# A change to a kernel

A Trainium2 kernel in raw Bass. Each change is traced through the code before it is run; then its result is given, and at the end why.

## The inputs

The reference program's inputs, by name, type and shape:

~~~text
L0_attn_hidden_states: float32 [2, 512, 256]
L0_attn_Wq: float32 [256, 256]
L0_attn_Wk: float32 [256, 64]
L0_attn_Wv: float32 [256, 64]
L0_attn_Wo: float32 [256, 256]
L0_ffn_w_gate_up: float32 [2048, 256]
L0_ffn_w_down: float32 [256, 1024]
L1_attn_W_in: float32 [768, 256]
L1_attn_b_in: float32 [768]
L1_attn_W_out: float32 [256, 256]
L1_attn_b_out: float32 [256]
L1_ffn_router_w: float32 [256, 8]
L1_ffn_gate_w: float32 [8, 256, 512]
L1_ffn_up_w: float32 [8, 256, 512]
L1_ffn_down_w: float32 [8, 512, 256]
~~~

## The kernel

This version passes the check below. Parts that the changes do not touch are left out, as marked.

~~~python
from contextlib import ExitStack
import numpy as np
import concourse.bass as bass
from concourse import mybir
ALU = mybir.AluOpType
ACT = mybir.ActivationFunctionType
F32 = mybir.dt.float32
BF16 = mybir.dt.bfloat16
I32 = mybir.dt.int32
AX = mybir.AxisListType.X
P = 128
B, S, D = 2, 512, 256
TOK = B * S
NT = TOK // P
TB = S // P
KD = D // P
HEADS, KVH, HD = 16, 4, 16
GR = HEADS // KVH
QKH = HEADS + KVH
INTER = 1024
NI = INTER // P
# ... lines 22 to 28 left out
KS = NSTACK * HD
# ... lines 30 to 37 left out
UNITS = B * KVH
STEPS = UNITS * TB
ROT = D // 2
def const_columns():
    widths = [("ident", P), ("before", P), ("ones", P), ("cos0", TB * 8), ("sin0e", TB * 4), ("sin0o", TB * 4),
              ("cos1", TB * ROT), ("sin1e", TB * ROT // 2), ("sin1o", TB * ROT // 2),
              ("desc", E), ("full", NT), ("lower", E * E), ("tile_id", MT), ("token", NT)]
    at, out = 0, {}
    for name, w in widths:
        out[name] = (at, w)
        at += w
    return out, at
def constants():
    cols, width = const_columns()
    c = np.zeros((P, width), np.float32)
    def put(name, a):
        lo, w = cols[name]
        c[:, lo:lo + w] = np.asarray(a, np.float32).reshape(-1, w) if np.asarray(a).size != w else np.ravel(a)
# ... lines 56 to 64 left out
    a = angles(HD // 2)
    put("cos0", np.repeat(np.cos(a), 2, axis=-1).reshape(P, -1))
    put("sin0e", -np.sin(a).reshape(P, -1))
    put("sin0o", np.sin(a).reshape(P, -1))
# ... lines 69 to 76 left out
    put("tile_id", np.arange(MT))
    put("token", p[:, None] + P * np.arange(NT)[None, :])
    return c
def empty_row():
# ... lines 81 to 86 stand in the diff
        for i in range(NI):
            fill += [("gate", b * NI + i, k) for k in range(KD)] + [("up", b * NI + i, k) for k in range(KD)]
        for j in range(TB):
            fill += [("down", b * TB + j, i) for i in range(NI)]
    cost = {"gate": 2, "up": 2, "down": 1}
# ... lines 92 to 118 stand in the diff
        for _ in range(n):
            f = fill.pop(0)
            spent += cost[f[0]]
            plan.append(f)
    early(2 * KD)
    plan += [("stack_T", 0, c) for c in (8, 0, 1, 9, 2, 3, 4, 5, 6, 7)]
    for m in range(16):
        plan.append(("score", m))
        if m % 2:
            early(1)
    plan += [("max_parts", 0)]
    early(1)
# ... lines 131 to 174 stand in the diff
    return {0: [("norm", 0)], 1: [("sum", 0)], 3: [("branch", 0)], 4: [("branch", 1)], 5: [("branch", 2)], 6: [("branch", 3)]}.get(i, [])
def two_gated_blocks(nc, x_in, wqkv_in, wo_in, wgu_in, wdn_in, win_in, bin_in, wout_in, bout_in,
                     router_in, experts_in, const_in, empty_in, out):
    cols, cwidth = const_columns()
    plan = attention_plan()
# ... lines 180 to 182 left out
    with ExitStack() as ctx:
        def sb(name, shape, dt=F32):
            return ctx.enter_context(nc.sbuf_tensor(name, shape, dt))
# ... lines 186 to 217 left out
        def slot_row(i, lo=0, hi=RW):
# ... lines 219 to 222 left out
        def const(name):
            lo, w = cols[name]
            return cst[:, lo:lo + w]
# ... lines 226 to 231 left out
        wo = wl0[:, 768:1280].rearrange("p (k n) -> p k n", k=KD)
        at = [0]
        def in_experts(words):
            at[0] += words
            assert at[0] <= E * EW
            return Wm[:, at[0] - words:at[0]]
        qs = in_experts(8192).bitcast(BF16).rearrange("p (b h s) -> p b h s", b=B, h=HEADS)
        ks = in_experts(2048).bitcast(BF16).rearrange("p (b h s) -> p b h s", b=B, h=KVH)
        hT = in_experts(NI * S).rearrange("p (i s) -> p i s", i=NI)
        qk = in_experts(NT * QKH * HD).rearrange("p (j n) -> p j n", j=NT)
        vaug = in_experts(NT * KVH * VW).rearrange("p (j g c) -> p j g c", j=NT, g=KVH)
# ... lines 243 to 246 left out
        late_expert = at[0] // EW
        stack_words = in_experts(TB * QKH * KS // 2)
        stack = stack_words.bitcast(BF16).rearrange("p (n c) -> p n c", c=KS)
        probs = Sa[:, 0:4096].rearrange("p (a h s) -> p a h s", a=2, h=GR)
        wgu = Sa[:, 4096:8192].rearrange("p (k n) -> p k n", k=KD)
        wdn = Sa[:, 8192:10240].rearrange("p (i n) -> p i n", i=NI)
        rot_a = gx[:, 0:5, :].rearrange("p a b -> p (a b)")
        qkv1 = (stack_words[:, 0:TB * 3 * D].rearrange("p (j n) -> p j n", j=TB), Sa[:, 0:TB * 3 * D].rearrange("p (j n) -> p j n", j=TB))
# ... lines 255 to 260 left out
        wsc = Sa[:, 9216:10240].rearrange("p (b k n) -> p b k n", b=B, k=KD)
# ... lines 262 to 264 left out
        ps = ctx.enter_context(nc.psum_tensor("ps", [P, 8, 512], F32))
        misc = ps[:, 5, :]
        miscb = misc.bitcast(BF16)
        x_in_s = [sem(f"x_loaded{b}") for b in range(B)]
        names = ("acol_psum acol_ready act_step attn_T_ready branch_free branch_psum branch_ready const_loaded "
# ... lines 270 to 276 stand in the diff
                 "wqkv_loaded wsc_ready x1_part xnT_psum xnT_ready xsT_ready xs_T y_ready ").split()
        s = {n: sem(n) for n in names}
        row_sem = [sem(f"max_rows_moved{a}") for a in range(2)]
# ... lines 280 to 285 left out
        def score_at(m):
            u, r = divmod(m, 16)
            return u // KVH, u % KVH, r // TB, r % TB
        bank_use = {}
        uses = {6: 0, 7: 0}
        misc_use = {}
        end_bank = {("attn_T", B - 1, 1): 2, ("wo", B - 1, 0): 0, ("wo", B - 1, 1): 1, ("rows_T", B - 1, 0): 0, ("rows_T", B - 1, 1): 1,
                    ("logits", B - 1): 2}
        end_use = {it: n for n, it in enumerate(end_bank)}
        for it in plan:
            if it in end_bank:
                continue
            if it[0] in ("gate", "up") and it[2] == 0:
# ... lines 299 to 301 left out
            elif it[0] in ("max_rows", "heads_norm", "attn_T", "wo", "rows_T", "logits") or it[:2] == ("stack_T", 1):
# ... lines 303 to 306 left out
            bank_use[it[:2]] = (b_, uses[b_])
# ... lines 308 to 312 left out
        def qkv1_bank(j):
            lo = 6 if j % 2 == 0 else 3
            return ps[:, lo:lo + 2, :]
        free_sem = {6: s["gate_free"], 7: s["up_free"]}
        stack_order = [it[2] for it in plan if it[:2] == ("stack_T", 0)]
# ... lines 318 to 322 left out
        def tiles_from(eng, n_tiles, i, tile, drain):
            if i == MT:
                drain(i)
                return
            with eng.If(n_tiles > i):
                tile(i)
# ... lines 329 to 334 stand in the diff
            sp.dma_start(cst[:, 0:early_c], const_in[:, 0:early_c]).then_inc(s["const_loaded"], 16)
            sp.dma_start(wqkv, wqkv_in).then_inc(s["wqkv_loaded"], 16)
            sp.dma_start(x[:, TB:NT, :], x_in[:, TB:NT, :]).then_inc(x_in_s[1], 16)
            sp.dma_start(wgu, wgu_in).then_inc(s["wgu_loaded"], 16)
            sp.dma_start(wdn, wdn_in).then_inc(s["wdn_loaded"], 16)
            sp.dma_start(wo, wo_in).then_inc(s["wo_loaded"], 16)
# ... lines 341 to 343 left out
            sp.dma_start(xs_dram.rearrange("(i p) d -> p i d", p=P),
                         empty_in.rearrange("p (o d) -> p o d", o=1).to_broadcast([P, MT, RW])).then_inc(s["slots_emptied"], 16)
            for u in range(UNITS):
                b, g = divmod(u, KVH)
                sp.wait_ge(s["misc_free"], misc_use[("max_rows", u)] + 1)
                for part in range(SPLIT):
                    sp.dma_start(qs[KS + part:KS + part + 1, b, GR * g:GR * g + GR, :],
                                 mrow[GR * part:GR * part + GR, u % 2, :]).then_inc(row_sem[u % 2], 16)
# ... lines 352 to 356 left out
            sp.wait_ge(s["wo_ready"], B * TB // 2)
            for e in range(E):
                if e == late_expert:
                    sp.wait_ge(s["qT_psum"], KD)
# ... lines 361 to 363 left out
                if e == FIRST_EXPERTS - 1:
                    sp.wait_ge(s["scattered"], 16 * NT)
                    sp.wait_ge(s["qkv1_psum"], NT)
# ... lines 367 to 385 left out
            for q in range(NT // 2):
                sp.wait_ge(s["out_ready"], q + 1)
# ... lines 388 to 391 left out
        def _(pool):
            nc.gpsimd.memset(vaug[:, :, :, HD:VW], 0.0).then_inc(s["vone"], 1)
            pool.wait_ge(s["vone"], 1)
# ... lines 395 to 400 stand in the diff
                                        ).then_inc(s["kv_ready"], 1)
            key_times_value(0)
            pool.wait_ge(s["slots"], 1)
# ... lines 404 to 423 left out
            for q in range(NT // 2):
# ... lines 425 to 427 left out
                nc.gpsimd.tensor_tensor(ya[:, 2 * q:2 * q + 2, :], yg[:, 2 * q:2 * q + 2, :], gx[:, 2 * q:2 * q + 2, :], ALU.mult
                                        ).then_inc(s["product_ready"], 1)
        @block.scalar
        def _(act):
            steps = [0]
            def chain(ins):
                steps[0] += 1
                ins.then_inc(s["act_step"], 1)
                act.wait_ge(s["act_step"], steps[0])
            def apply_norm(b):
                act.wait_ge(s["std_ready"], B + b + 1)
                for j in range(TB * b, TB * b + TB):
                    nc.scalar.activation(xn[:, j, 0:D], x[:, j, :], ACT.Identity, scale=st1[:, 4, j:j + 1], bias=st1[:, 5, j:j + 1]
                                         ).then_inc(s["rows_norm"], 1)
# ... lines 442 to 447 left out
            for b in range(B):
                lo = 4 - 4 * b
                act.wait_ge(s["qkv_psum"], TB * (b + 1))
                for c in range(2):
                    nc.scalar.activation(qk[:, TB * b + 2 * c:TB * b + 2 * c + 2, :], ps[:, lo + 2 * c:lo + 2 * c + 2, 0:QKH * HD],
                                         ACT.Copy).then_inc(s["qk_copied"], 1)
                nc.scalar.activation(vaug[:, TB * b:TB * b + TB, :, 0:HD],
                                     ps[:, lo:lo + TB, QKH * HD:QKH * HD + KVH * HD].rearrange("p j (g c) -> p j g c", g=KVH),
                                     ACT.Copy).then_inc(s["v_copied"], 1)
            def slot_copies(b):
                act.wait_ge(s["parts_in"], b + 1)
                st4 = stack.rearrange("p (j h) c -> p j h c", j=TB)
                for to, of in ((3, 0), (4, 0), (5, 1)):
                    nc.scalar.activation(st4[:, :, 0:HEADS, HD * to:HD * to + HD], st4[:, :, 0:HEADS, HD * of:HD * of + HD], ACT.Copy
                                         ).then_inc(s["slots_copied"], 1)
            def key_squares(b):
                for j in range(TB * b, TB * b + TB):
                    act.wait_ge(s["rope_q"], b + 1)
                    chain(nc.scalar.activation(squares, qkv1[b][:, j % TB, D:2 * D], ACT.Square, accum_out=st1[:, 2, j:j + 1]))
                nc.scalar.activation(st1[:, 3, TB * b:TB * b + TB], st1[:, 2, TB * b:TB * b + TB], ACT.Copy).then_inc(s["ksum_sq"], 1)
            slot_copies(0)
            for it in plan:
                kind = it[0]
                if kind == "prob":
                    _, n, hh = it
                    act.wait_ge(s["prob_ready"], 4 * n + hh + 1)
                    if n >= 2 and hh == 0:
# ... lines 475 to 481 stand in the diff
                    n = stack_order.index(c) if b == 0 else 10 + c
                    if b or n % 2 == 0:
                        src, dst = stacked(b, c, n)
# ... lines 485 to 491 stand in the diff
                    bank, read, _ = place(it)
                    act.wait_ge(s["rows_T"], KD * b + k + 1)
                    nc.scalar.activation(xnT[:, k, S * b:S * b + S], bank, ACT.Copy).then_inc(read, 1)
                elif kind == "logits":
                    b = it[1]
                    bank, read, _ = place(it)
                    act.wait_ge(s["logits"], b + 1)
                    nc.scalar.activation(small[:, 0, 32 * b:32 * b + 32], bank[:, 0:32], ACT.Exp, scale=-1.0).then_inc(read, 1)
                elif kind == "gate" and it[2] == KD - 1:
                    c = it[1]
                    act.wait_ge(s["gate_ready"], c + 1)
                    if c >= 2:
                        act.wait_ge(s["gate_free"], bank_use[("gate", c - 2)][1] + 1)
                    nc.scalar.activation(tanh_g[:, c % 2, :], ps[:, 6, :], ACT.Tanh, scale=0.5).then_inc(s["tanh_done"], 1)
                elif kind == "down" and it[2] == NI - 1:
                    j = it[1]
                    act.wait_ge(s["down_ready"], j + 1)
                    act.wait_ge(s["up_free"], bank_use[("up", NI * (j // TB) + NI - 1)][1] + 1)
                    if j >= 2:
                        bk, n = bank_use[("down", j - 2)]
                        act.wait_ge(free_sem[bk], n + 1)
                    nc.scalar.activation(gated[:, j % 2, 0:D], ps[:, 6 + j % 2, 0:D], ACT.Tanh, scale=0.25).then_inc(s["down_tanh"], 1)
                elif kind == "max_rows":
# ... lines 515 to 518 left out
                    nc.scalar.activation(mrow[0:SPLIT * GR, u % 2, :], miscb[0:SPLIT * GR, 0:S], ACT.Copy).then_inc(s["misc_free"], 1)
                elif kind == "attn_T":
# ... lines 521 to 526 left out
            def q_copy(n):
                b, k = divmod(n, KD)
                act.wait_ge(s["qT_psum"], n + 1)
                nc.scalar.activation(xnT[:, k, S * b:S * b + S], ps[:, 7, :], ACT.Copy).then_inc(s["qT_ready"], 1)
# ... lines 531 to 550 left out
            for n in range(B * KD):
# ... lines 552 to 562 left out
        def _(dve):
            steps = [0]
            def chain(ins):
                steps[0] += 1
                ins.then_inc(s["dve_step"], 1)
                dve.wait_ge(s["dve_step"], steps[0])
            def inverse_root(j0, j1):
                v, y, t = st1[:, 0, j0:j1], st1[:, 4, j0:j1], st1[:, 1, j0:j1]
                chain(nc.vector.tensor_scalar(t.bitcast(I32), v.bitcast(I32), 1, None, ALU.logical_shift_right))
                chain(nc.vector.tensor_scalar(y.bitcast(I32), t.bitcast(I32), -1.0, float(0x5F3759DF), ALU.mult, ALU.add))
                for _ in range(3):
# ... lines 574 to 580 stand in the diff
                chain(last)
# ... lines 582 to 587 stand in the diff
                                               ).then_inc(s["std_ready"], 1)
            def apply_norm(layer, b):
                dve.wait_ge(s["std_ready"], B * layer + b + 1)
                for j in range(TB * b, TB * b + TB):
                    nc.vector.tensor_scalar(xn[:, j, 0:D], x[:, j, :], st1[:, 4, j:j + 1], st1[:, 5, j:j + 1], ALU.mult, ALU.add
# ... lines 593 to 637 stand in the diff
                    dve.wait_ge(s["stack_T"], 10 * B)
                nc.vector.tensor_tensor(qkv1[j // TB][:, j % TB, :], qkv1_bank(j).rearrange("p a n -> p (a n)")[:, 0:3 * D], bin_b[:], ALU.add
                                        ).then_inc(s["qkv1_ready"], 1)
            def rope1(b):
                r2 = qkv1[b][:, :, 0:2 * D].rearrange("p j (q n) -> p j q n", q=2)
                rot = r2[:, :, :, 0:ROT]
                pair = rot.rearrange("p j q (r two) -> p j q r two", two=2)
                n_ = TB * 2 * ROT
                ta = rope_t[:, 0:n_].rearrange("p (j q n) -> p j q n", j=TB, q=2)
                tb = rope_t[:, n_:2 * n_].rearrange("p (j q n) -> p j q n", j=TB, q=2)
                tbp = tb.rearrange("p j q (r two) -> p j q r two", two=2)
                half = [P, TB, 2, ROT // 2]
                angle = lambda name, shape: const(name).rearrange("p (j o n) -> p j o n", j=TB, o=1).to_broadcast(shape)
                if b:
                    dve.wait_ge(s["rope_q"], b)
                dve.wait_ge(s["qkv1_ready"], TB * (b + 1))
                nc.vector.tensor_tensor(ta, rot, angle("cos1", [P, TB, 2, ROT]), ALU.mult)
                nc.vector.tensor_tensor(tbp[:, :, :, :, 0], pair[:, :, :, :, 1], angle("sin1e", half), ALU.mult)
# ... lines 656 to 662 stand in the diff
                    m = it[1]
                    b, g, hh, t = score_at(m)
                    dve.wait_ge(s["score_ready"], m + 1)
                    if m % 16 == 0 and m:
                        dve.wait_ge(s["mparts_ready"], m // 16)
                    nc.vector.tensor_reduce(nmax[:, 4 * t + hh:4 * t + hh + 1], ps[:, m % 2, :], AX, ALU.max,
                                            negate=True).then_inc(s["max_done"], 1)
                elif kind == "stack_T" and it[1] == 0:
                    n = stack_order.index(it[2])
                    if n % 2:
# ... lines 673 to 685 stand in the diff
                    if u:
                        dve.wait_ge(s["mrow_psum"], u)
                    v = nmax[:].rearrange("p (t h) -> p t h", t=TB)
                    r0 = nres[:, 0, :].rearrange("p (t h) -> p t h", t=TB)
                    chain(nc.vector.tensor_copy(mparts[:, :, 0, :], v))
# ... lines 691 to 697 stand in the diff
                    if i < 2 and b:
# ... lines 699 to 704 stand in the diff
                        dve.wait_ge(s["down_ready"], TB * b)
                    nc.vector.tensor_tensor(hT[:, i, :], gated[:, c % 2, :], ps[:, 7, :], ALU.mult).then_inc(s["up_free"], 1)
                    dve.wait_ge(s["up_free"], bank_use[("up", c)][1] + 1)
# ... lines 708 to 713 stand in the diff
                elif kind == "heads_out":
                    u = it[1]
                    dve.wait_ge(s["values_done"], TB * (u + 1))
                    if u:
                        dve.wait_ge(s["heads_T"], u)
                    nc.vector.tensor_copy(oTs, ps[:, 4, :]).then_inc(s["heads_copied"], 1)
                elif kind == "heads_norm":
                    u = it[1]
                    b, g = divmod(u, KVH)
                    o4 = misc.rearrange("p (t h c) -> p t h c", t=TB, h=GR)
                    dve.wait_ge(s["heads_T"], u + 1)
                    r = rsum[:].rearrange("p (t h o) -> p t h o", t=TB, o=1)
                    chain(nc.vector.reciprocal(r, o4[:, :, :, HD:HD + 1]))
                    if g == 0 and b:
                        dve.wait_ge(s["attn_T_ready"], KD * b)
                    nc.vector.tensor_tensor(an[:, :, 64 * g:64 * g + 64].rearrange("p t (h c) -> p t h c", h=GR),
                                            o4[:, :, :, 0:HD], r.to_broadcast([P, TB, GR, HD]), ALU.mult).then_inc(s["misc_free"], 1)
                elif kind == "wo":
# ... lines 732 to 735 left out
                    for a in (0, 1):
                        bk, k_ = bank_use[("down", j + a)]
# ... lines 738 to 741 left out
                    nc.vector.tensor_tensor(t, t, bank, ALU.mult).then_inc(read, 1)
                    dve.wait_ge(read, value)
                    nc.vector.scalar_tensor_tensor(xx, t, 0.25, xx, ALU.mult, ALU.add).then_inc(s["x1_part"], 1)
                elif kind == "qkv1":
                    qkv1_bias(it[1])
                elif kind == "rope1":
                    rope1(it[1])
# ... lines 749 to 751 left out
            desc = const("desc").rearrange("p (o e) -> p o e", o=1).to_broadcast([P, NT, E])
# ... lines 753 to 759 left out
            dve.wait_ge(*place(("logits", B - 1))[1:])
# ... lines 761 to 769 left out
            nc.vector.tensor_tensor(before_tile(3), before_tile(2), before_tile(2, 4), ALU.add).then_inc(s["onehot"], 1)
# ... lines 771 to 778 left out
            end = nres[:, 1, 0:8]
# ... lines 780 to 792 left out
            nc.vector.tensor_copy(smi[:], t8b).then_inc(s["slots"], 1)
# ... lines 794 to 799 left out
            nc.vector.tensor_copy(tiles_n[:], end[:, E - 1:E]).then_inc(s["tile_experts"], 1)
# ... lines 801 to 803 left out
            def key_norms():
                dve.wait_ge(s["ksum_sq"], B)
# ... lines 806 to 815 left out
            def branch(c):
                two = lambda a: a[:, 2 * c:2 * c + 2, 0:D]
# ... lines 818 to 822 left out
                nc.vector.tensor_tensor(two(gx), two(gx), two(xn), ALU.add).then_inc(s["branch_ready"], 1)
# ... lines 824 to 828 left out
            def tile(i):
# ... lines 830 to 836 left out
                nc.vector.tensor_tensor(hm[:, i % 2, :], gated[:, i % 2, :], ps[:, 2 + i % 2, :], ALU.mult).then_inc(s["e_h"], 1)
# ... lines 838 to 850 left out
            for q in range(NT // 2):
                two = lambda a: a[:, 2 * q:2 * q + 2, :].rearrange("p j n -> p (j n)")
                dve.wait_ge(s["w_tanh"], q + 1)
                dve.wait_ge(s["product_ready"], q + 1)
                chain(nc.vector.scalar_tensor_tensor(two(ya), two(yt), 1.0, two(ya), ALU.add, ALU.mult))
                nc.vector.scalar_tensor_tensor(two(x), two(ya), 0.25, two(x), ALU.mult, ALU.add).then_inc(s["out_ready"], 1)
        @block.tensor
        def _(pe):
            pe.wait_ge(s["const_loaded"], 16)
# ... lines 860 to 874 left out
            pe.wait_ge(s["qk_copied"], 2)
# ... lines 876 to 885 left out
            def qkv(j):
# ... lines 887 to 891 left out
                elif j == 1:
                    pe.wait_ge(s["exp_done"], GR * STEPS)
                    pe.wait_ge(s["heads_copied"], UNITS)
# ... lines 895 to 900 left out
                last.then_inc(s["qkv1_psum"], 1)
            for it in plan:
                kind = it[0]
                if kind == "stack_T":
                    _, b, c = it
                    n = stack_order.index(c) if b == 0 else 10 + c
                    if b == 0 and n == 0 or b and c == 0:
                        pe.wait_ge(s["parts_done"], b + 1)
# ... lines 909 to 913 left out
                    elif n == 2:
                        pe.wait_ge(s["qk_copied"], 2 * B)
                        pe.wait_ge(s["v_copied"], B)
# ... lines 917 to 921 left out
                    last.then_inc(s["stack_T"], 1)
                elif kind == "rows_T":
# ... lines 924 to 929 left out
                    last.then_inc(s["rows_T"], 1)
                elif kind == "logits":
# ... lines 932 to 935 left out
                    if bank is misc:
                        pe.wait_ge(*place(("rows_T", b, KD - 1))[1:])
                    for k in range(KD):
                        pe.wait_ge(*place(("rows_T", b, k))[1:])
# ... lines 940 to 943 left out
                    last.then_inc(s["logits"], 1)
                elif kind == "score":
                    m = it[1]
                    b, g, hh, t = score_at(m)
                    if m == 0:
                        pe.wait_ge(s["stack_copied"], 5)
                        pe.wait_ge(s["stack_copied2"], 5)
                        pe.wait_ge(s["vone"], 3)
                    if m == 16 * KVH:
                        pe.wait_ge(s["misc_free"], misc_use[("stack_T", 1, 9)] + 1)
# ... lines 954 to 965 left out
                elif kind == "prob":
                    _, n, hh = it
# ... lines 968 to 974 left out
                    nc.tensor.matmul(ps[:, 2 + hh % 2, :], ks[0:KM, b, g, P * t:P * t + P], qs[0:KM, b, GR * g + hh, :],
                                     start=True, stop=True).then_inc(s["prob_ready"], 1)
                elif kind == "values":
# ... lines 978 to 980 left out
                    pe.wait_ge(s["exp_done"], GR * (n + 1))
# ... lines 982 to 994 left out
                elif kind == "attn_T":
                    _, b, k = it
                    bank = place(it)[0]
                    g = (KVH // KD) * (k + 1) - 1 if b == B - 1 else KVH - 1
                    pe.wait_ge(s["misc_free"], misc_use[("heads_norm", KVH * b + g)] + 1)
# ... lines 1000 to 1003 left out
                elif kind == "wo_half":
                    b = it[1]
                    pe.wait_ge(*place(("attn_T", b, 0))[1:])
                    pe.wait_ge(s["max_done"], 16 * UNITS)
                    for c in range(TB // 2):
                        for a in range(2):
                            wo_product(b, c, a, 0, place(("wo", b, c))[0])
                elif kind == "wo":
                    _, b, c = it
                    pe.wait_ge(*place(("attn_T", b, KD - 1))[1:])
                    pe.wait_ge(s["wo_loaded"], 16)
                    misc_bank(it)
                    for a in range(2):
                        for k in range(1 if b == B - 1 else 0, KD):
                            last = wo_product(b, c, a, k, place(it)[0])
                    last.then_inc(s["wo_ready"], 1)
                elif kind == "qkv1":
                    qkv(it[1])
                elif kind in ("gate", "up"):
                    _, c, k = it
                    b, i = divmod(c, NI)
                    bk, n = bank_use[(kind, c)]
                    if k == 0 and n:
                        pe.wait_ge(free_sem[bk], n)
                    col = P * i + (INTER if kind == "up" else 0)
                    ins = nc.tensor.matmul(ps[:, bk, :], wgu[:, k, col:col + P], xnT[:, k, S * b:S * b + S], start=k == 0, stop=k == KD - 1)
                    if k == KD - 1:
                        ins.then_inc(s[kind + "_ready"], 1)
                elif kind == "down":
                    _, j, i = it
                    bk, n = bank_use[("down", j)]
                    if i == 0:
# ... lines 1036 to 1043 stand in the diff
                        ins.then_inc(s["down_ready"], 1)
            qkv(TB)
            pe.wait_ge(s["onehot"], 1)
            nc.tensor.matmul(ps[:, 5, 0:NT * E + E], const("before"), onehot, start=True, stop=False)
            nc.tensor.matmul(ps[:, 5, 0:NT * E + E], const("ones"), before_tile(3), start=False, stop=True).then_inc(s["counts"], 1)
            for j in range(TB + 1, NT):
                qkv(j)
            def rows_T(i):
# ... lines 1052 to 1096 left out
            def q_T(n):
                b, k = divmod(n, KD)
                pe.wait_ge(s["rope_q"], b + 1)
                if n:
                    pe.wait_ge(s["qT_ready"], n)
                for t in range(TB):
                    last = nc.tensor.transpose(ps[:, 7, P * t:P * t + P], qkv1[b][:, t, P * k:P * k + P], ident)
                last.then_inc(s["qT_psum"], 1)
            def token_sum():
                pe.wait_ge(s["qT_ready"], B * KD)
                pe.wait_ge(s["norm_ready"], 1)
                pe.wait_ge(s["kv_ready"], B)
# ... lines 1109 to 1115 left out
            def branch(c):
                if c == 0:
                    pe.wait_ge(s["wsc_ready"], B * KD)
# ... lines 1119 to 1127 left out
            pe.wait_ge(s["slots"], 1)
# ... lines 1129 to 1175 left out
~~~

## The check

Each version is built for the chip and then run in the instruction-level simulator with its race detector on. The run must end, and the outputs must be finite and agree with the reference within bounds. A version can fail by a data race, a semaphore race, a deadlock, NaN or inf, wrong values, a read of memory that it has not written, or a refusal by the build. The simulator fills memory that was never written with NaN and refuses most reads of bytes that still belong to an earlier tile. The race detector takes semaphore waits and drains, with what follows from them, as order. Queue order serves between TensorE's matmuls and transposes, except in the row-tile case below; on another engine it does not order a compute instruction's write after an earlier compute instruction's read, whatever the distance. It also counts as data races, when nothing orders them, two engines on one PSUM bank and 32-partition quadrant, reads included; two matmuls from different row tiles of one tiling mode into one bank and quadrant; and two Pool instructions in which different Q7 cores both read or both write the same 16 partitions, the cores being counted from each operand's start partition. A wait on an engine's compute instruction covers its earlier compute instructions. Most reads of SBUF or PSUM bytes last written under another tensor's name are refused, padding included.

## Change 1, to the kernel above

~~~diff
--- before.py
+++ after.py
@@ -81,6 +81,7 @@
     r = np.zeros((P, RW), np.float32)
     r.view(np.int32)[:, TOKEN_COL] = TOK
     return r
+SCORES_OF = ((0, 6), (6, 12), (12, 16), (16, 16))
 def attention_plan():
     fill = []
     for b in range(B):
@@ -92,27 +93,24 @@
     total = sum(cost[f[0]] for f in fill)
     spent = 0
     after = {}
-    for u in range(UNITS):
-        after.setdefault(4 * u + 4, []).append(("heads_out", u))
-        after.setdefault(4 * u + 5, []).append(("heads_norm", u))
-    for stage in range(4):
-        after.setdefault(stage, []).append(("prep", 1, stage))
-    for c in range(10):
-        after.setdefault(4 + 7 * c // 10, []).append(("stack_T", 1, c))
-    for b in range(B):
-        at = 4 * (TB * b + KVH - 1) + 6
-        if b < B - 1:
-            after.setdefault(at, []).extend(("attn_T", b, k) for k in range(KD))
-            after.setdefault(at + 1, []).extend(("wo", b, c) for c in range(TB // 2))
-            after.setdefault(at + 2, []).append(("norm1", b))
-            after.setdefault(at + 4, []).extend(("rows_T", b, k) for k in range(KD))
-            after.setdefault(at + 5, []).append(("logits", b))
+    def due(step, h, *stages):
+        after.setdefault((step, h), []).extend(stages)
+    for u in range(UNITS - 1):
+        due(4 * u + 4, 1, ("heads_out", u))
+        due(4 * u + 5, 0, ("heads_norm", u))
+    due(3, 3, ("slots", 1))
+    for c, where in enumerate(((4, 1), (4, 3), (5, 3), (6, 1), (7, 0), (7, 2), (8, 1), (8, 3), (9, 3), (10, 1))):
+        due(*where, ("stack_T", 1, c))
+    for step, h, stage in ((17, 2, ("attn_T", 0, 0)), (18, 0, ("attn_T", 0, 1)), (18, 2, ("wo", 0, 0)), (19, 1, ("wo", 0, 1)),
+                           (19, 2, ("norm_sums", 0)), (20, 0, ("norm_root", 0)), (20, 2, ("norm_apply", 0)),
+                           (21, 2, ("rows_T", 0, 0)), (22, 0, ("rows_T", 0, 1)), (22, 2, ("logits", 0))):
+        due(step, h, stage)
     last = B - 1
-    after.setdefault(STEPS - 4, []).append(("attn_T", last, 0))
-    after.setdefault(STEPS - 3, []).append(("wo_half", last))
-    after[STEPS].append(("qkv1", 0))
-    after[STEPS + 1] += [("qkv1", 1), ("attn_T", last, 1), ("wo", last, 0), ("wo", last, 1), ("norm1", last), ("qkv1", 2), ("qkv1", 3),
-                         ("rope1", 0), ("rows_T", last, 0), ("rows_T", last, 1), ("logits", last)]
+    due(STEPS - 4, 3, ("attn_T", last, 0))
+    due(STEPS - 3, 3, ("wo_half", last))
+    end = [("heads_out", UNITS - 1), ("qkv1", 0), ("heads_norm", UNITS - 1), ("qkv1", 1), ("attn_T", last, 1), ("wo", last, 0),
+           ("wo", last, 1), ("norm_sums", last), ("norm_root", last), ("norm_apply", last), ("qkv1", 2), ("qkv1", 3),
+           ("rope1", 0), ("rows_T", last, 0), ("rows_T", last, 1), ("logits", last)]
     plan = []
     def early(n):
         nonlocal spent
@@ -131,44 +129,33 @@
     plan += [("max_rows", 0)]
     early(3)
     start = spent
-    for n in range(STEPS + 2):
+    def take(upto):
+        nonlocal spent
+        while fill and spent < upto:
+            f = fill.pop(0)
+            spent += cost[f[0]]
+            plan.append(f)
+    for n in range(STEPS):
         u, t = divmod(n, TB)
-        step = []
-        live = n < STEPS
-        budget = start + (total - start) * (n + 1) // STEPS if live else total
-        def take(upto):
-            nonlocal spent
-            while fill and spent < upto:
-                f = fill.pop(0)
-                spent += cost[f[0]]
-                step.append(f)
-        if live:
-            todo = []
-            if u + 1 < UNITS and t < 3:
-                lo, hi = (0, 6, 11, 16)[t], (0, 6, 11, 16)[t + 1]
-                todo = [("score", 16 * (u + 1) + m) for m in range(lo, hi)]
-            q = (budget - spent + 3) // 4
-            for hh in range(GR):
-                step.append(("prob", n, hh))
-                if hh == 1 and n > 0:
-                    step.append(("values", n - 1))
-                    step += [x for x in after.get(n, []) if x[0] == "heads_out"]
-                cut = (len(todo) + (GR - 1 - hh)) // (GR - hh)
-                step += todo[:cut]
-                todo = todo[cut:]
-                take(min(budget, spent + q))
-            if u + 1 < UNITS and t == 2:
-                step.append(("max_parts", u + 1))
-            step += [x for x in after.get(n, []) if x[0] != "heads_out"]
-            if u + 1 < UNITS and t == 2:
-                take(min(total, spent + 2))
-                step.append(("max_rows", u + 1))
-        else:
-            if n == STEPS:
-                step.append(("values", n - 1))
-            step += after.get(n, [])
+        budget = start + (total - start) * (n + 1) // STEPS
+        share = (budget - spent + GR - 1) // GR
+        scores = [("score", 16 * (u + 1) + m) for m in range(*SCORES_OF[t])] if u + 1 < UNITS else []
+        for hh in range(GR):
+            plan.append(("prob", n, hh))
+            if hh == 1 and n > 0:
+                plan.append(("values", n - 1))
+            cut = -(-len(scores) // (GR - hh if t < 2 else max(2 - hh, 1)))
+            plan += scores[:cut]
+            scores = scores[cut:]
+            if u + 1 < UNITS and t == 2 and hh == 1:
+                plan.append(("max_parts", u + 1))
+            take(min(budget, spent + share))
+            plan += after.pop((n, hh), [])
+        if u + 1 < UNITS and t == 2:
+            plan.append(("max_rows", u + 1))
         take(budget)
-        plan += step
+    plan += [("values", STEPS - 1)] + end
+    assert not after
     assert not fill
     return plan
 def side_work(i):
@@ -270,7 +257,7 @@
                  "cos1 counts down_ready down_tanh dve_step e_down e_gate e_gated e_h e_tanh e_up end_free exp_done "
                  "experts_here gate_free gate_ready heads_T heads_copied hmT_ready hm_T identb_ready ksum_sq "
                  "kv_ready late_loaded logits max_done misc_free mparts_ready mrow_psum norm_ready onehot "
-                 "out_ready parts_done parts_in prob_ready product_ready qT_psum qT_ready qk_copied qkv1_psum "
+                 "out_ready parts_done parts_in pool_step prob_ready product_ready qT_psum qT_ready qk_copied qkv1_psum "
                  "qkv1_ready qkv_psum results_stored rope_q rows_T rows_norm scattered score_ready slots "
                  "slots_copied slots_emptied stack_T stack_copied stack_copied2 std_ready tanh_done tile_experts "
                  "up_free up_ready v_copied values_done vone w_tanh wdn_loaded wgu_loaded wo_loaded wo_ready "
@@ -329,6 +316,44 @@
                 tiles_from(eng, n_tiles, i + 1, tile, drain)
             with eng.Else():
                 drain(i)
+        def prepare(b, stage, eng, ops, chain):
+            rows = qk[:, TB * b:TB * b + TB, :].rearrange("p j (h c) -> p j h c", c=HD)
+            heads = qk[:, TB * b:TB * b + TB, :].rearrange("p j (h c) -> p (j h) c", c=HD)
+            rot = rows[:, :, :, 0:8]
+            pair = rot.rearrange("p j h (r two) -> p j h r two", two=2)
+            ta = rot_a[:, 0:TB * QKH * 8].rearrange("p (j h c) -> p j h c", j=TB, h=QKH)
+            tb = rot_a[:, TB * QKH * 8:TB * QKH * 16].rearrange("p (j h c) -> p j h c", j=TB, h=QKH)
+            tbp = tb.rearrange("p j h (r two) -> p j h r two", two=2)
+            res = rot_a[:, 0:TB * QKH * HD].rearrange("p (n c) -> p n c", c=HD)
+            res4 = res.rearrange("p (j h) c -> p j h c", j=TB)
+            shape4 = [P, TB, QKH, 4]
+            angle = lambda name, c, shape: const(name).rearrange("p (j o c) -> p j o c", j=TB, o=1).to_broadcast(shape)
+            st4 = stack.rearrange("p (j h) c -> p j h c", j=TB)
+            def slot(a, h0=0, h1=QKH):
+                return st4[:, :, h0:h1, HD * a:HD * a + HD]
+            if stage == 0:
+                eng.wait_ge(s["qk_copied"], 2 * (b + 1))
+                if b:
+                    eng.wait_ge(s["parts_done"], b)
+                    eng.wait_ge(s["const_loaded"], 16)
+                ops.tensor_tensor(ta, rot, angle("cos0", 8, [P, TB, QKH, 8]), ALU.mult)
+                ops.tensor_tensor(tbp[:, :, :, :, 0], pair[:, :, :, :, 1], angle("sin0e", 4, shape4), ALU.mult)
+                chain(ops.tensor_tensor(tbp[:, :, :, :, 1], pair[:, :, :, :, 0], angle("sin0o", 4, shape4), ALU.mult))
+                chain(ops.tensor_tensor(rot, ta, tb, ALU.add))
+            elif stage == 1:
+                if b:
+                    eng.wait_ge(s["stack_T"], 10 * b)
+                chain(ops.tensor_copy(slot(0), rows))
+                chain(ops.tensor_tensor(res, heads, stack[:, :, 0:HD], ALU.subtract))
+            elif stage == 2:
+                ops.tensor_copy(slot(1), res4).then_inc(s["parts_in"], 1)
+                eng.wait_ge(s["parts_in"], b + 1)
+            else:
+                ops.tensor_tensor(slot(2, 0, HEADS), res4[:, :, 0:HEADS, :], slot(1, 0, HEADS), ALU.subtract)
+                ops.tensor_tensor(slot(3, HEADS), res4[:, :, HEADS:, :], slot(1, HEADS), ALU.subtract)
+                ops.tensor_copy(slot(2, HEADS), slot(0, HEADS))
+                ops.tensor_copy(slot(5, HEADS), slot(0, HEADS))
+                ops.tensor_copy(slot(4, HEADS), slot(1, HEADS)).then_inc(s["parts_done"], 1)
         @block.sync
         def _(sp):
             sp.dma_start(x[:, 0:TB, :], x_in[:, 0:TB, :]).then_inc(x_in_s[0], 16)
@@ -395,6 +420,14 @@
             nc.gpsimd.memset(vaug[:, :, :, HD:HD + 1], 1.0).then_inc(s["vone"], 1)
             pool.wait_ge(s["vone"], 2)
             nc.gpsimd.memset(ks[KS:P, :, :, :], 1.0).then_inc(s["vone"], 1)
+            pool.wait_ge(s["vone"], 3)
+            steps = [0]
+            def chain(ins):
+                steps[0] += 1
+                ins.then_inc(s["pool_step"], 1)
+                pool.wait_ge(s["pool_step"], steps[0])
+            for stage in range(4):
+                prepare(1, stage, pool, nc.gpsimd, chain)
             def key_times_value(b):
                 pool.wait_ge(s["rope_q"], b + 1)
                 nc.gpsimd.tensor_tensor(kv[:, TB * b:TB * b + TB, :], qkv1[b][:, :, D:2 * D], qkv1[b][:, :, 2 * D:3 * D], ALU.mult
@@ -475,7 +508,7 @@
                         act.wait_ge(s["values_done"], n - 1)
                     nc.scalar.activation(probs[:, n % 2, hh, :], ps[:, 2 + hh % 2, :], ACT.Exp,
                                          scale=float(HD) ** -0.5).then_inc(s["exp_done"], 1)
-                elif kind == "prep" and it[2] == 3:
+                elif kind == "slots":
                     slot_copies(1)
                 elif kind == "stack_T":
                     _, b, c = it
@@ -485,7 +518,7 @@
                         act.wait_ge(s["stack_T"], n + 1)
                         nc.scalar.activation(dst, src.rearrange("p (h s) -> p h s", h=2), ACT.Copy
                                              ).then_inc(s["misc_free" if b else "stack_copied"], 1)
-                elif kind == "norm1" and it[1] < B - 1:
+                elif kind == "norm_apply" and it[1] < B - 1:
                     apply_norm(it[1])
                 elif kind == "rows_T":
                     _, b, k = it
@@ -574,7 +607,7 @@
                     chain(nc.vector.tensor_tensor(t, y, y, ALU.mult))
                     chain(nc.vector.scalar_tensor_tensor(t, t, -0.5, v, ALU.mult, ALU.mult))
                     chain(nc.vector.scalar_tensor_tensor(y, t, 1.5, y, ALU.add, ALU.mult))
-            def norm_stats(b):
+            def norm_sums(b):
                 j0, j1 = TB * b, TB * b + TB
                 for j in range(j0, j1):
                     last = nc.vector.bn_stats(bn[:, j, :], x[:, j, :])
@@ -582,6 +615,8 @@
                 for j in range(j0, j1):
                     last = nc.vector.bn_aggr(mv[:, j, :], bn[:, j, :])
                 chain(last)
+            def norm_root(b):
+                j0, j1 = TB * b, TB * b + TB
                 chain(nc.vector.tensor_scalar_add(st1[:, 0, j0:j1], mv[:, j0:j1, 1], LN_EPS))
                 inverse_root(j0, j1)
                 nc.vector.scalar_tensor_tensor(st1[:, 5, j0:j1], mv[:, j0:j1, 0], -1.0, st1[:, 4, j0:j1], ALU.mult, ALU.mult
@@ -593,45 +628,11 @@
                                             ).then_inc(s["rows_norm"], 1)
             for b in range(B):
                 dve.wait_ge(x_in_s[b], 16)
-                norm_stats(b)
+                norm_sums(b)
+                norm_root(b)
                 apply_norm(0, b)
             dve.wait_ge(s["const_loaded"], 16)
             nc.vector.tensor_copy(identb[:], ident).then_inc(s["identb_ready"], 1)
-            def prepare(b, stage):
-                rows = qk[:, TB * b:TB * b + TB, :].rearrange("p j (h c) -> p j h c", c=HD)
-                heads = qk[:, TB * b:TB * b + TB, :].rearrange("p j (h c) -> p (j h) c", c=HD)
-                rot = rows[:, :, :, 0:8]
-                pair = rot.rearrange("p j h (r two) -> p j h r two", two=2)
-                ta = rot_a[:, 0:TB * QKH * 8].rearrange("p (j h c) -> p j h c", j=TB, h=QKH)
-                tb = rot_a[:, TB * QKH * 8:TB * QKH * 16].rearrange("p (j h c) -> p j h c", j=TB, h=QKH)
-                tbp = tb.rearrange("p j h (r two) -> p j h r two", two=2)
-                res = rot_a[:, 0:TB * QKH * HD].rearrange("p (n c) -> p n c", c=HD)
-                res4 = res.rearrange("p (j h) c -> p j h c", j=TB)
-                shape4 = [P, TB, QKH, 4]
-                angle = lambda name, c, shape: const(name).rearrange("p (j o c) -> p j o c", j=TB, o=1).to_broadcast(shape)
-                st4 = stack.rearrange("p (j h) c -> p j h c", j=TB)
-                def slot(a, h0=0, h1=QKH):
-                    return st4[:, :, h0:h1, HD * a:HD * a + HD]
-                if stage == 0:
-                    dve.wait_ge(s["qk_copied"], 2 * (b + 1))
-                    nc.vector.tensor_tensor(ta, rot, angle("cos0", 8, [P, TB, QKH, 8]), ALU.mult)
-                    nc.vector.tensor_tensor(tbp[:, :, :, :, 0], pair[:, :, :, :, 1], angle("sin0e", 4, shape4), ALU.mult)
-                    chain(nc.vector.tensor_tensor(tbp[:, :, :, :, 1], pair[:, :, :, :, 0], angle("sin0o", 4, shape4), ALU.mult))
-                    chain(nc.vector.tensor_tensor(rot, ta, tb, ALU.add))
-                elif stage == 1:
-                    if b:
-                        dve.wait_ge(s["stack_T"], 10 * b)
-                    chain(nc.vector.tensor_copy(slot(0), rows))
-                    chain(nc.vector.tensor_tensor(res, heads, stack[:, :, 0:HD], ALU.subtract))
-                elif stage == 2:
-                    nc.vector.tensor_copy(slot(1), res4).then_inc(s["parts_in"], 1)
-                    dve.wait_ge(s["parts_in"], b + 1)
-                else:
-                    nc.vector.tensor_tensor(slot(2, 0, HEADS), res4[:, :, 0:HEADS, :], slot(1, 0, HEADS), ALU.subtract)
-                    nc.vector.tensor_tensor(slot(3, HEADS), res4[:, :, HEADS:, :], slot(1, HEADS), ALU.subtract)
-                    nc.vector.tensor_copy(slot(2, HEADS), slot(0, HEADS))
-                    nc.vector.tensor_copy(slot(5, HEADS), slot(0, HEADS))
-                    nc.vector.tensor_copy(slot(4, HEADS), slot(1, HEADS)).then_inc(s["parts_done"], 1)
             def qkv1_bias(j):
                 dve.wait_ge(s["qkv1_psum"], j + 1)
                 if j == 0:
@@ -656,7 +657,7 @@
                 chain(nc.vector.tensor_tensor(tbp[:, :, :, :, 1], pair[:, :, :, :, 0], angle("sin1o", half), ALU.mult))
                 nc.vector.tensor_tensor(rot, ta, tb, ALU.add).then_inc(s["rope_q"], 1)
             for stage in range(4):
-                prepare(0, stage)
+                prepare(0, stage, dve, nc.vector, chain)
             for it in plan:
                 kind = it[0]
                 if kind == "score":
@@ -673,13 +674,13 @@
                         src, dst = stacked(0, it[2], n)
                         dve.wait_ge(s["stack_T"], n + 1)
                         nc.vector.tensor_copy(dst, src.rearrange("p (h s) -> p h s", h=2)).then_inc(s["stack_copied2"], 1)
-                elif kind == "prep":
-                    prepare(it[1], it[2])
-                elif kind == "norm1":
+                elif kind == "norm_sums":
                     dve.wait_ge(s["x1_part"], TB // 2 * (it[1] + 1))
-                    norm_stats(it[1])
-                    if it[1] == B - 1:
-                        apply_norm(1, it[1])
+                    norm_sums(it[1])
+                elif kind == "norm_root":
+                    norm_root(it[1])
+                elif kind == "norm_apply" and it[1] == B - 1:
+                    apply_norm(1, it[1])
                 elif kind == "max_parts":
                     u = it[1]
                     dve.wait_ge(s["max_done"], 16 * (u + 1))
@@ -691,7 +692,7 @@
                     chain(nc.vector.tensor_tensor(r0, v, mparts[:, :, 0, :], ALU.subtract))
                     chain(nc.vector.tensor_copy(mparts[:, :, 1, :], r0))
                     nc.vector.tensor_tensor(mparts[:, :, 2, :], r0, mparts[:, :, 1, :], ALU.subtract).then_inc(s["mparts_ready"], 1)
-                elif kind == "up" and it[2] == KD - 1:
+                elif kind == "up" and it[2] == 0:
                     c = it[1]
                     b, i = divmod(c, NI)
                     dve.wait_ge(s["tanh_done"], c + 1)
@@ -699,6 +700,9 @@
                         dve.wait_ge(s["down_tanh"], TB * b)
                     nc.vector.scalar_tensor_tensor(gated[:, c % 2, :], tanh_g[:, c % 2, :], 1.0, ps[:, 6, :], ALU.add, ALU.mult
                                                    ).then_inc(s["gate_free"], 1)
+                elif kind == "up" and it[2] == KD - 1:
+                    c = it[1]
+                    b, i = divmod(c, NI)
                     dve.wait_ge(s["gate_free"], bank_use[("gate", c)][1] + 1)
                     dve.wait_ge(s["up_ready"], c + 1)
                     if b and i == 0:
@@ -708,6 +712,8 @@
                 elif kind == "down" and it[2] == NI - 1:
                     j = it[1]
                     dve.wait_ge(s["down_tanh"], j + 1)
+                    if j == 0:
+                        dve.wait_ge(s["parts_done"], B)
                     bk, n = bank_use[("down", j)]
                     nc.vector.scalar_tensor_tensor(gx[:, j, :], gated[:, j % 2, 0:D], 1.0, ps[:, bk, 0:D], ALU.add, ALU.mult
                                                    ).then_inc(free_sem[bk], 1)
@@ -1036,8 +1042,8 @@
                         pe.wait_ge(free_sem[bk], n)
                         if j == 0:
                             pe.wait_ge(s["wdn_loaded"], 16)
-                        if j % TB == 0:
-                            pe.wait_ge(s["up_free"], bank_use[("up", NI * (j // TB) + NI - 1)][1] + 1)
+                    if j % TB == 0:
+                        pe.wait_ge(s["up_free"], bank_use[("up", NI * (j // TB) + i)][1] + 1)
                     ins = nc.tensor.matmul(ps[:, bk, 0:D], hT[:, i, P * (j % TB):P * (j % TB) + P], wdn[:, i, :],
                                            start=i == 0, stop=i == NI - 1)
                     if i == NI - 1:
~~~

### Trace

1. Hunks in order.
- `SCORES_OF`: score ranges per step for 16 scores of a unit.
- `attention_plan`: stages keyed by (step, head); `prep` items and `norm1` vanish; `slots`, `norm_sums`, `norm_root`, `norm_apply` appear; the end list becomes explicit.
- Names: adds semaphore `pool_step`.
- `prepare` moves out of the Vector block and takes `eng, ops, chain`; touches `qk`, `rot_a` (inside `gx`), `stack`, `parts_in`, `parts_done`.
- Pool: waits `vone` 3, then runs `prepare(1, ...)`.
- Scalar: `slot_copies(1)` on `slots`; `apply_norm` on `norm_apply`.
- Vector: norm split in two; `prepare(0)` call changes; `up` split in two plan positions; `parts_done` wait at `down` 0.
- TensorE: `up_free` wait per `i` for the first down product of a batch.

2. Does every keyed stage get popped? `heads_out` u=0..6 falls on (4,1)..(28,1), `heads_norm` on (5,0)..(29,0); the rest lie between (3,3) and (29,3). All are below STEPS = 32 with h below 4, so `assert not after` holds. `take(budget)` at n=31 has budget `total`, so `assert not fill` holds.

3. Do the scores all come before `max_parts`? At t=0, six scores cut as 2, 2, 1, 1. At t=1 likewise. At t=2, four scores: hh=0 cuts ceil(4/2)=2, hh=1 cuts ceil(2/1)=2, then `("max_parts", u + 1)`. 6+6+4=16, so `dve.wait_ge(s["max_done"], 16 * (u + 1))` can be met. At t=3 the range is empty. `max_rows` closes step 4u+2, ahead of prob 4(u+1).

4. Are the values and head stages in a workable order? At step 4u+4, `values` 4u+3 enters at hh=1, then `heads_out` u from (4u+4,1). `heads_norm` u is at (4u+5,0), before `values` 4u+4 at hh=1 of that step. `act.wait_ge(s["values_done"], n - 1)` at prob n needs values n-2, placed in step n-1. The tail has `values` 31, `heads_out` 7, `qkv1` 0, `heads_norm` 7, `qkv1` 1, which is the former sequence. No stage waits on a later plan item here.

5. Pool operands: `rows`, `rot_a`, `stack` and `cst` are SBUF, and no PSUM appears in `prepare`; the Trainium skill's GPSIMD engine page bars only PSUM. The operations are `tensor_tensor` and `tensor_copy`, with at most three free dims such as [P, 4, 20, 8]. The instructions start at partition 0 and cover 128 partitions. The one with another start, `memset(ks[KS:P...])`, is completed by `pool.wait_ge(s["vone"], 3)` before them, so the warning about Q7 cores is answered.

6. Who orders the shared `rot_a`? Vector's `prepare(0)` ends with `then_inc(s["parts_done"], 1)`, and Pool waits `parts_done` at 1 before its first write. That wait covers the earlier Vector reads of `res`. Later Vector writes `gx[:, j, :]` in `down`; `if j == 0: dve.wait_ge(s["parts_done"], B)` waits for Pool's last increment, and Pool's reads of `rot_a` precede that instruction. Rows 1 to 4 follow on the same queue behind that wait. Ordered in both directions.

7. Within Pool: `ta` and the two `tbp` products; the third is chained, so a wait on it covers the others. `rot` is then written and chained; its earlier readers `ta` and `tbp` are complete. Stage 1 waits `stack_T` 10, so TensorE has finished with batch 0's stack; `slot(0)` is chained before `res` reads it, and `res` overwrites `ta`/`tb` only after the chained add. Stage 2 waits `parts_in` 2 before stage 3 reads `slot(1)`. The stage 3 outputs are disjoint: slots 2, 3, 2, 5 and 4 over separate head ranges.

8. Pool against Scalar on `stack`: `slot_copies(1)` waits `parts_in` 2, which covers slots 0 and 1. It writes slots 3, 4, 5 of heads 0 to 15; Pool's stage 3 writes slots 3, 4, 5 only for `HEADS` onward, and slot 2. No byte overlaps. The source `qk` rows of batch 1 are covered by `wait_ge(s["qk_copied"], 4)`. The constants `cos0`, `sin0e`, `sin0o` come with `const_loaded` 16, the same wait that precedes their use on Vector.

9. Can `parts_in` or `parts_done` be met by the wrong increment? Vector makes the first of each, and Pool makes its own only after seeing `parts_done` at 1. Value 1 is always Vector's and value 2 always Pool's. `pool_step` has one incrementer and one waiter.

10. Can Pool, Scalar, TensorE and Vector lock? Pool needs `qk_copied` 4, which Scalar issues before its plan loop, and `stack_T` 10, all of which stand in the plan before the first score. Nothing there needs Pool beyond `vone` 3, raised first. Scalar's stall at (3,3) and TensorE's `parts_done` 2 at (4,1) therefore end. Vector's wait at `down` 0: the early items are 4+8+1+3=16 with cost 2 each, so about 32 units, then 160/32=5 per step; `down` 0 needs 72 units, about step 8. For `prepare(1)` Pool needs nothing from Vector after `prepare(0)` and the stack copies. No cycle.

11. `wo` for batch 0 uses `bank_use[("down", j + a)]`, so downs 0 to 3 must precede it on Vector. They end at 96 units, about step 12; `wo` is at (18,2) and (19,1). `attn_T` 0 at (17,2) follows `heads_norm` 3 at (17,0), and `heads_norm` 4 at (21,0) follows the last `attn_T` copy at (18,0). `stack_T` (1,9) at (10,1) precedes score 64 at step 12. Met.

12. Split `up`. At `up` k=0 Vector waits `tanh_done` c+1; Scalar issued tanh at gate k=KD-1, earlier in the plan. The write of `gated[:, c % 2]` follows the read by product c-2, since each product is followed by `dve.wait_ge(s["up_free"], bank_use[("up", c)][1] + 1)`. For c=8, TensorE's gate 8 waited for `down` 2 on bank 6 before tanh 8; for c=9, up 8 waited for `down` 3 on bank 7 and Vector saw `up_ready` 9. The two `up` items are adjacent in `fill`, so no `down` comes between. `b, i` is set in both branches.

13. TensorE `down` for j=0 or 4: each `i` waits `bank_use[("up", 8*(j//4)+i)][1] + 1`, the increment of the instruction writing `hT[:, i]`. By i=7 all are covered, and j=1 to 3 follow on the queue. Could bank 7 be read meanwhile by Vector? Down 0 uses bank 6, and its `free_sem` wait covers gate 7. Different banks.

14. Norm split: `norm_sums` ends with `chain(last)`, so `mv` is complete for `norm_root`. `std_ready` reaches 3 for Scalar's `apply_norm(0)` and 4 for Vector's `apply_norm(1, 1)`, which expects 2+1+1=4. Plan order is sums, root, apply in both places. `rows_T` 0 at (21,2) follows `norm_apply` at (20,2).

15. Forecast. Nothing printed fails. The riskiest new access is Pool's use of `rot_a` inside `gx` beside Vector; it is closed by `eng.wait_ge(s["parts_done"], b)` on one side and the `parts_done` B wait at `down` 0 on the other. The residue lies in left-out lines around bank assignment and the `misc` users, which follow plan order. A pass is expected.

Verdict before the run: it passes the check (chance of passing: 87 in 100).

### Result

The version passed the check.

## Why change 1 passed

A near version failed with a data race:

~~~text
RaceCondition: Serialization hazard (Pool instruction with Q7 core 0 writing SBUF partitions 96-111 then Pool instruction with Q7 core 6 writing SBUF partitions 96-111): the earlier instruction is Pool instruction #7 and engine Pool is only synchronized with Pool instructions through #6 when the current instruction issues; two Q7 cores both reading, or both writing, the same 16 SBUF partitions at the same time can corrupt data and hang the Pool engine (seen on trn2 hardware). Make the Pool engine wait for the earlier instruction's completion before it issues the current one.
Earlier instruction:
[cut]
~~~

From that version to this one:

~~~diff
--- before.py
+++ after.py
@@ -421,4 +421,5 @@
             pool.wait_ge(s["vone"], 2)
             nc.gpsimd.memset(ks[KS:P, :, :, :], 1.0).then_inc(s["vone"], 1)
+            pool.wait_ge(s["vone"], 3)
             steps = [0]
             def chain(ins):
~~~

The change gives Pool 128-partition work right after `nc.gpsimd.memset(ks[KS:P, :, :, :], 1.0)`. That memset starts at partition 96 (six 16-wide slots, 0 to 5, and the message's 96-111), so its core 0 writes partitions 96-111. In an instruction starting at partition 0, core 6 writes them.

The added `pool.wait_ge(s["vone"], 3)` holds Pool until the memset has completed. The near version lacks only that line: the message finds Pool synchronized through #6 while #7 is outstanding, with core 0 and then core 6 writing 96-111. #7 is likely this memset, the other likely the first `prepare` product into `ta`; the message names neither. The waits on `qk_copied`, `parts_done` and `const_loaded` do not cover the memset.

The rule on two cores sharing 16 partitions, counted from the operand's start, comes from the check and message. The Trainium skill's GPSIMD engine page agrees that consecutive Pool instructions are no barrier between cores. Before the change, the next Pool work, `key_times_value(0)`, waited on `rope_q`, behind TensorE's own `vone` 3 wait at score 0.

`rot_a`, moved between Vector and Pool, is kept ordered by the two `parts_done` waits; no run removes those.

On a chip. No chip run of this version is shown, and a pass in the simulator leaves that open.

The trace in hindsight. Step 5 decided the case: it singled out the memset's different start partition and closed it with `pool.wait_ge(s["vone"], 3)`, the line the near version lacks. Step 15 named `rot_a` as the riskiest access instead; its two `parts_done` waits hold as steps 6 and 9 read them. Recounted and confirmed: 16 early items and 32 units, 5 units per step, down 0 ending at 72 units, downs 0 to 3 at 96. Steps 11 to 13 lean partly on bank assignment and `misc` lines that are left out; the pass settles those doubts for the simulator.

To carry over. When work moves to the Pool queue, compare its operands' start partitions with those of the Pool instruction before it; where they differ and both read or both write the same 16 partitions, look for a wait on the earlier one's completion.
